# A change to a kernel

A Trainium2 kernel in raw Bass. Each change is traced through the code before it is run; then its result is given, and at the end why.

## The inputs

The reference program's inputs, by name, type and shape:

~~~text
x: float32 [3125, 256]
src: int32 [103125]
dst: int32 [103125]
edge_attr_8: float32 [103125, 8]
edge_weight: float32 [103125]
L0_gnn_Wq: float32 [256, 256]
L0_gnn_Wk: float32 [256, 256]
L0_gnn_Wv: float32 [256, 256]
L0_gnn_Wo: float32 [256, 256]
L0_ffn_router_w1: float32 [256, 128]
L0_ffn_router_b1: float32 [128]
L0_ffn_router_w2: float32 [128, 6]
L0_ffn_router_b2: float32 [6]
L0_ffn_expert_w1: float32 [6, 256, 256]
L0_ffn_expert_b1: float32 [6, 256]
L0_ffn_expert_w2: float32 [6, 256, 256]
L0_ffn_expert_b2: float32 [6, 256]
L0_ffn_expert_w3: float32 [6, 256, 256]
L0_ffn_expert_b3: float32 [6, 256]
L1_gnn_weight: float32 [256, 256]
L1_gnn_attn_l: float32 [4, 64]
L1_gnn_attn_r: float32 [4, 64]
L1_ffn_Wr: float32 [256, 8]
L1_ffn_br: float32 [8]
L1_ffn_W1: float32 [8, 256, 256]
L1_ffn_b1: float32 [8, 256]
L1_ffn_g1: float32 [8, 256]
L1_ffn_be1: float32 [8, 256]
L1_ffn_m1: float32 [8, 256]
L1_ffn_v1: float32 [8, 256]
L1_ffn_W2: float32 [8, 256, 256]
L1_ffn_b2: float32 [8, 256]
L1_ffn_g2: float32 [8, 256]
L1_ffn_be2: float32 [8, 256]
L1_ffn_m2: float32 [8, 256]
L1_ffn_v2: float32 [8, 256]
L1_ffn_Wo: float32 [8, 256, 256]
L1_ffn_bo: float32 [8, 256]
L2_gnn_W: float32 [2, 128, 256]
L2_gnn_b: float32 [2, 128]
L2_gnn_a: float32 [2, 256]
L2_ffn_weight: float32 [256, 256]
L2_ffn_bias: float32 [256]
L3_gnn_W: float32 [256, 256]
L3_gnn_b: float32 [256]
L3_ffn_gamma: float32 [256]
L3_ffn_beta: float32 [256]
L3_ffn_Wr: float32 [256, 8]
L3_ffn_br: float32 [8]
L3_ffn_W1: float32 [8, 256, 512]
L3_ffn_b1: float32 [8, 512]
L3_ffn_W2: float32 [8, 512, 256]
L3_ffn_b2: float32 [8, 256]
~~~

## The kernel

This version passes the check below. Parts that the changes do not touch are left out, as marked.

~~~python
import concourse.bass as bass
from concourse import mybir
from contextlib import ExitStack
fp32 = mybir.dt.float32
i32 = mybir.dt.int32
bf16 = mybir.dt.bfloat16
ALU = mybir.AluOpType
ACT = mybir.ActivationFunctionType
AX = mybir.AxisListType
P = 128
N = 3125
F = 256
# ... lines 13 to 26 left out
    def sem(self, name):
        self.sems.append(self.nc.alloc_semaphore(f"{self.name}_{name}"))
        return self.sems[-1]
# ... lines 30 to 36 left out
def rows_at(ap):
    return bass.IndirectOffsetOnAxis(ap=ap, axis=0)
# ... lines 39 to 274 left out
        before = s.sb("before", [P, Ex, Ex])
# ... lines 276 to 605 left out
def sparse_moe_phase(nc, name, ident_dram, before_dram, x_dram, out_dram, sorted_dram, router, gate, w1, act_1, b1,
# ... lines 607 to 616 left out
    with ExitStack() as ctx:
# ... lines 618 to 777 left out
        with nc.Block() as block:
# ... lines 779 to 839 left out
            def _(pool):
# ... lines 841 to 852 left out
                def wait_apart(sem, value):
                    pool.wait_ge(sem, value)
                    pool.sem_inc(pool_waited, 1)
                for g in range(GROUPS):
                    wait_apart(place_ready, g + 1)
                    for t in range(g * GROUP, (g + 1) * GROUP):
                        for c in range(2):
                            pool.indirect_dma_start(out=sorted_dram, in_=xn[:, t, :], in_offset=None,
                                                    out_offset=rows_at(place_i[:, c, t:t + 1])).then_inc(scattered, 16)
                wait_apart(plan_ready, 1)
                wait_apart(base_stored, 16 * GROUPS)
                with pool.Fori(0, block_total(pool) + 1) as j:
                    wait_apart(ys_ready, j + 1)
                    for c in range(2):
                        pool.indirect_dma_start(out=out_dram, in_=ys[:, c, :], in_offset=None,
                                                out_offset=rows_at(target[:, c:c + 1]), compute_op=ALU.add,
# ... lines 869 to 1173 left out
                    dve.scalar_tensor_tensor(x[:, j, :], value[:], 0.0, x[:, j, :], ALU.max, ALU.add)
                    dve.drain().then_inc(base_ready, 1)
                if slab:
                    dve.wait_ge(slab_bias_loaded, 16)
                    for j in range(TILES):
                        take_slab(j)
                        g = j // GROUP - 1
                        if g >= 0 and j % GROUP == 1:
                            choose(g)
                        elif g >= 0 and j % GROUP == 2:
                            put(g)
                        elif j % GROUP == GROUP - 1:
                            norm(j // GROUP)
                    choose(GROUPS - 1)
                    put(GROUPS - 1)
                else:
                    for step in range(GROUPS + 2):
                        if step < GROUPS:
                            norm(step)
                        if step > 1:
                            put(step - 2)
                        if 0 < step <= GROUPS:
                            choose(step - 1)
                plan()
                def copy_turned(b):
                    dve.wait_ge(xs_turned, b + 2)
                    dve.tensor_copy(xT[:].rearrange("p k n -> p (k n)"), pX[:, 0:2 * PAIR]).then_inc(xs_ready, 1)
                    dve.tensor_copy(side[:], xs[:, :, F:ROW]).then_inc(xs_read, 1)
                    dve.drain()
                def share_out(j):
                    dve.wait_ge(ys_stored, j * 32 + 16)
                    dve.tensor_copy(target[:], aimed[:])
                    for a in range(2):
                        dve.tensor_scalar(ys[:, a, :], plain[:, a, :], part[:, a, 0:1], None, ALU.mult)
                    dve.drain().then_inc(ys_ready, 1)
                def weigh(e):
                    number_of = side[:, :, TARGET_ROW - F]
                    dve.tensor_scalar(outside[:], number_of, 0.0, beyond[:, 0:1], ALU.is_equal, ALU.mult)
                    dve.tensor_scalar(inside[:], number_of, -1.0, float(NP - 1), ALU.mult, ALU.add)
                    dve.tensor_scalar(is_first[:], side[:, :, CHOICE - F:CHOICE - F + 1], float(e), None, ALU.is_equal)
                    dve.drain()
                    dve.tensor_tensor(aimed[:], inside[:], outside[:], ALU.add)
                    dve.tensor_tensor(part[:], is_first[:], side[:, :, AHEAD - F:AHEAD - F + 1], ALU.mult)
                    dve.drain()
                    dve.tensor_tensor(part[:], part[:], side[:, :, SHARE - F:SHARE - F + 1], ALU.add)
                    dve.drain()
                def run(e, b):
                    share_out(b)
                    weigh(e)
                    copy_turned(b + 1)
                    for a in range(2):
                        dve.wait_ge(out_product, b * 2 + (a + 1))
                        dve.tensor_tensor(plain[:, a, :], pX[:, (a + 1) * 512:(a + 1) * 512 + F], bc[:, e, :], ALU.add)\
                            .then_inc(plain_ready, 1)
                    dve.drain()
                dve.memset(plain[:], 0.0)
                dve.memset(part[:], 0.0)
                dve.tensor_scalar(aimed[:], beyond[:, 0:1].to_broadcast([P, 2]), float(NP - 1), None, ALU.add)
                dve.drain()
                dve.wait_ge(weights_loaded, 16 * len(weights))
                copy_turned(0)
                blocks_of(dve, run)
                share_out(block_total(dve))
def ffn0(nc, a, x, out, by_expert):
    p = "L0_ffn_"
    sparse_moe_phase(nc, "ffn0", a["ident"], a["before"], x, out, by_expert[0:6 * REGION, :],
                     (a[p + "router_w1"], a[p + "router_b1"], a[p + "router_w2"], a[p + "router_b2"]),
                     "softmax_top2_softmax", a[p + "expert_w1"], ACT.Relu, a[p + "expert_b1"],
                     a[p + "expert_w2"], a[p + "expert_b2"], a[p + "expert_w3"], a[p + "expert_b3"])
def ffn1(nc, a, x, out):
    p = "L1_ffn_"
    moe_phase(nc, "ffn1", a["ident"], x, out, (a[p + "Wr"], a[p + "br"]), "softmax", a[p + "W1"],
              [(ACT.Relu, *(a[p + n + str(i)] for n in ("b", "g", "be", "m", "v"))) for i in (1, 2)],
              a[p + "W2"], a[p + "Wo"], a[p + "bo"])
def ffn3(nc, a, x, slab, out, by_expert):
    p = "L3_ffn_"
    sparse_moe_phase(nc, "ffn3", a["ident"], a["before"], x, out, by_expert, (a[p + "Wr"], a[p + "br"]),
                     "top2_softmax", a[p + "W1"], ACT.Gelu, a[p + "b1"], None, None, a[p + "W2"], a[p + "b2"],
                     inner_norm=(a[p + "gamma"], a[p + "beta"]), slab=slab)
R = 8
SETS = 4
SLOTS = 64
MAIN = SLOTS // R
ALL_TILES = TILES + 3
N_EXTRA, EXTRA_BASE = 0, 1
NODE, START, DEGREE, TARGET = 0, 1, 2, 3
EDGE_ROWS = -(-E // P)
BUCKETS = P
HEADS = 8
HD = F // HEADS
MSG = HEADS * (HD + 1)
STATE = MSG + HEADS
EDGE = 1 + HEADS
BIG = 1e30
SCALE = float(HD) ** 0.5
ALL_BODIES = TILES * MAIN + 2 * SETS + SETS
def find_edges(nc, s, perm, edges_dram, edges):
    slot = s.sb("edge_slot", [P, SLOTS])
    degree = s.sb("edge_degree", [P, TILES])
    pen = s.sb("edge_pen", [P, GROUP, SLOTS])
    slot_set = s.sem("edge_slot_set")
    edges_loaded = [s.sem(f"edges_loaded{g}") for g in range(GROUPS)]
    def gather(pool):
        pool.iota(slot[:], [[1, SLOTS]], base=0, channel_multiplier=0, allow_small_or_imprecise_dtypes=True)\
            .then_inc(slot_set, 1)
        for k in range(TILES):
            pool.indirect_dma_start(out=edges[:, k].rearrange("p s c -> p (s c)"), out_offset=None, in_=edges_dram,
                                    in_offset=rows_at(perm[:, k, START:START + 1])).then_inc(edges_loaded[k // GROUP], 16)
    def compute(dve, g):
        if g == 0:
            dve.tensor_copy(degree[:], perm[:, 0:TILES, DEGREE])
            dve.wait_ge(slot_set, 1)
            dve.drain()
        mine = slice(g * GROUP, (g + 1) * GROUP)
        dve.tensor_tensor(pen[:], slot[:].rearrange("p (a s) -> p a s", a=1).to_broadcast([P, GROUP, SLOTS]),
                          degree[:, mine].rearrange("p (t a) -> p t a", a=1).to_broadcast([P, GROUP, SLOTS]), ALU.is_ge)
        dve.drain()
        dve.tensor_scalar(pen[:], pen[:], -BIG, None, ALU.mult)
        dve.drain()
        dve.wait_ge(edges_loaded[g], 16 * GROUP)
        bias = edges[:].bitcast(fp32)[:, mine, :, 1:EDGE]
        dve.tensor_tensor(bias, bias, pen[:].rearrange("p t (s a) -> p t s a", a=1).to_broadcast([P, GROUP, SLOTS, HEADS]),
                          ALU.add)
        dve.drain()
    return gather, compute
def front_phase(nc, name, a, ends_dram, keys_dram, order_dram, perm, counts, natural, place, main_bodies, edges, kv_dram,
                q_dram):
    with ExitStack() as ctx:
        s = Scope(nc, ctx, name)
        before = s.sb("before", [P, P])
        ones = s.sb("ones", [P, P])
        apart = s.sb("apart", [P, P])
        shift = s.sb("shift", [P, P])
        corner = s.sb("corner", [P, P])
        ends = s.sb("ends", [P, EDGE_ROWS], i32)
        endsf = s.sb("endsf", [P, EDGE_ROWS])
        under = s.sb("under", [P, EDGE_ROWS], bf16)
        node = s.sb("node", [P, ALL_TILES], i32)
        nodef = s.sb("nodef", [P, TILES])
        rowf = s.sb("rowf", [P, TILES])
        row = s.sb("row", [P, TILES], i32)
        keyf = s.sb("keyf", [P, GROUP, P])
        below = s.sb("below", [P, GROUP, P])
        within = s.sb("within", [P, TILES])
        start = s.sb("start", [P, TILES + 1])
        deg = s.sb("deg", [P, TILES])
        bucket = s.sb("bucket", [P, TILES])
        iota_bucket = s.sb("iota_bucket", [P, BUCKETS])
        hot = s.sb("hot", [P, BUCKETS, TILES])
        again = s.sb("again", [P, BUCKETS, TILES])
        run = s.sb("run", [P, BUCKETS, TILES])
        keys = run[:].bitcast(i32).rearrange("p b k -> p (b k)").rearrange("p (k b) -> p k b", b=P)
        mine = s.sb("mine", [P, BUCKETS])
        total = s.sb("total", [P, BUCKETS])
        offset = s.sb("offset", [P, BUCKETS])
        rankf = s.sb("rankf", [P, TILES])
        onesf = s.sb("onesf", [P, BUCKETS])
        record = s.sb("record", [P, TILES, 4], i32)
        spare = s.sb("spare", [P, 3, 4], i32)
        degf = s.sb("degf", [P, TILES])
        most = s.sb("most", [P, TILES])
        bodies = s.sb("bodies", [P, ALL_TILES], i32)
        workf = s.sb("workf", [P, ALL_TILES])
        sumf = s.sb("sumf", [P, ALL_TILES])
        ident = s.sb("ident", [P, P])
        w = s.sb("w", [P, 2, 3 * F])
# ... lines 1340 to 1380 left out
        with nc.Block() as block:
# ... lines 1382 to 1398 left out
            def _(pool):
# ... lines 1400 to 1411 left out
                for k in range(TILES):
                    if k % GROUP == 0:
                        pool.wait_ge(row_ready, k // GROUP + 1)
                    pool.indirect_dma_start(out=keys[:, k, :], out_offset=None, in_=keys_dram,
                                            in_offset=rows_at(row[:, k:k + 1])).then_inc(keys_loaded[k // GROUP], 16)
                for k in range(TILES):
                    if k % GROUP == 0:
                        pool.wait_ge(place_ready, k // GROUP + 1)
                    pool.indirect_dma_start(out=order_dram, in_=record[:, k, :], in_offset=None,
                                            out_offset=rows_at(place[:, k:k + 1])).then_inc(scattered, 16)
# ... lines 1422 to 1511 left out
            def _(dve):
# ... lines 1513 to 1588 left out
                dve.drain()
                dve.tensor_tensor(offset[:], offset[:], p_count[:, 0:BUCKETS], ALU.add)
                dve.drain()
                for g in range(GROUPS):
                    of = run[:, :, tiles_of(g)]
                    dve.tensor_tensor(of, of, offset[:].rearrange("p (b a) -> p b a", a=1).to_broadcast([P, BUCKETS, GROUP]),
                                      ALU.add)
                    dve.drain()
                    dve.tensor_tensor(of, of, hot[:, :, tiles_of(g)], ALU.mult)
                    dve.drain()
                    dve.tensor_reduce(rankf[:, tiles_of(g)], of.rearrange("p b k -> p k b"), AX.X, ALU.add)
                    dve.drain()
                    dve.tensor_copy(place[:, tiles_of(g)], rankf[:, tiles_of(g)])
                    dve.drain().then_inc(place_ready, 1)
                for k in range(3):
                    dve.tensor_copy(perm[:, TILES + k, NODE:NODE + 1], node[:, 0:1])
                    dve.tensor_copy(perm[:, TILES + k, START:TARGET], spare[:, k, START:TARGET])
                    dve.tensor_copy(perm[:, TILES + k, TARGET:TARGET + 1], node[:, TILES:TILES + 1])
                measure(3)
                scale(3)
                measure(4)
                dve.wait_ge(perm_loaded, 16)
                dve.tensor_copy(degf[:], perm[:, 0:TILES, DEGREE]).then_inc(degf_ready, 1)
                dve.wait_ge(most_ready, 1)
                dve.memset(workf[:], 1.0)
                dve.drain()
                dve.tensor_scalar(workf[:, 0:TILES], most[:], float(R - 1), float(R), ALU.add, ALU.max)
                dve.drain()
                dve.tensor_scalar(workf[:, TILES:ALL_TILES], workf[:, TILES:ALL_TILES], float(R - 1), None, ALU.add)
                dve.drain()
                dve.tensor_copy(bodies[:], workf[:])
                dve.drain()
                dve.tensor_scalar(bodies[:], bodies[:], R.bit_length() - 1, None, ALU.logical_shift_right)
                dve.drain()
                table = counts[:].rearrange("p (k c) -> p k c", c=2)
                dve.tensor_scalar(main_bodies[:], bodies[:, 0:TILES], float(MAIN), None, ALU.min)
                dve.tensor_scalar(table[:, :, N_EXTRA], bodies[0:1, :], float(MAIN), 0.0, ALU.subtract, ALU.max)
                dve.drain()
                dve.tensor_copy(workf[0:1, :], table[:, :, N_EXTRA])
                dve.drain()
                dve.tensor_tensor_scan(sumf[0:1, :], onesf[0:1, 0:ALL_TILES], workf[0:1, :], 0.0, ALU.mult, ALU.add)
                dve.drain()
                dve.tensor_tensor(sumf[0:1, :], sumf[0:1, :], workf[0:1, :], ALU.subtract)
                dve.drain()
                dve.tensor_copy(table[:, :, EXTRA_BASE], sumf[0:1, :])
                dve.drain().then_inc(done, 1)
                dve.wait_ge(done, 1)
                scale(4)
                for g in range(GROUPS):
                    mark_unused(dve, g)
def attention_phase(nc, name, a, perm, main_bodies, edges, kv_dram, q_dram, state_dram):
    with ExitStack() as ctx:
        s = Scope(nc, ctx, name)
        q = s.sb("q", [P, TILES, F])
        all_got = s.sb("got", [P, SETS, R, 2 * F])
        got = [all_got[:, k] for k in range(SETS)]
        index = [s.sb(f"index{k}", [P, R], i32) for k in range(SETS)]
        prod = [s.sb(f"prod{v}", [P, R, HEADS, HD + 1]) for v in range(2)]
        msg = [s.sb(f"msg{v}", [P, R + 1, HEADS, HD + 1]) for v in range(2)]
        score = [s.sb(f"score{v}", [P, R + 1, HEADS]) for v in range(2)]
        peak = [s.sb(f"peak{v}", [P, HEADS]) for v in range(2)]
        keep = [s.sb(f"keep{v}", [P, HEADS]) for v in range(2)]
        out = [s.sb(f"out{v}", [P, STATE]) for v in range(2)]
        ident = s.sb("ident", [P, P])
        number = s.sb("number", [P, ALL_BODIES])
        ones = s.sb("ones", [P, TILES])
        ends = s.sb("ends", [P, TILES])
        past = all_got[:].rearrange("p s r f -> p (s r f)")[:, 0:ALL_BODIES * TILES]\
            .rearrange("p (b t) -> p b t", t=TILES)
        tile = s.sb("tile", [P, ALL_BODIES])
        turn = s.sb("turn", [P, ALL_BODIES])
        first = s.sb("first", [P, ALL_BODIES])
        tile_of = s.sb("tile_of", [P, ALL_BODIES], i32)
        piece_of = s.sb("piece_of", [P, ALL_BODIES], i32)
        groups = s.sb("groups", [P, 1], i32)
        p_msg = [s.ps(f"p_msg{v}", [P, 512]) for v in range(2)]
        p_weight = [s.ps(f"p_weight{v}", [P, 512]) for v in range(2)]
        p_q = [s.ps(f"p_q{v}", [P, 512]) for v in range(2)]
        const_loaded = s.sem("const_loaded")
        number_set = s.sem("number_set")
        plan_ready = s.sem("plan_ready")
        q_loaded = s.sem("q_loaded")
        index_ready = s.sem("index_ready")
        gathered = [s.sem(f"gathered{k}") for k in range(SETS)]
        released = [s.sem(f"released{k}") for k in range(SETS)]
        pool_waited = s.sem("pool_waited")
        staged = s.sem("staged")
        shifted = s.sem("shifted")
        weights_ready = s.sem("weights_ready")
        keep_ready = s.sem("keep_ready")
        messages_ready = s.sem("messages_ready")
        summed = s.sem("summed")
        out_ready = s.sem("out_ready")
        stored = s.sem("stored")
        all_stored = s.sem("all_stored")
        bias = edges[:].bitcast(fp32).rearrange("p t s c -> p (t s) c")
        source = edges[:].rearrange("p t s c -> p (t s) c")
        def group_count(eng):
            return eng.value_load(groups[0:1, 0:1], min_val=1, max_val=TILES * MAIN // SETS)
        with nc.Block() as block:
            @block.sync
            def _(sp):
                sp.dma_start(ident[:], a["ident"]).then_inc(const_loaded, 16)
                sp.wait_ge(plan_ready, 1)
                with sp.Fori(0, group_count(sp)) as g:
                    for k in range(SETS):
                        b = g * SETS + k
                        t = sp.value_load(tile_of[0:1, bass.ds(b, 1)], min_val=0, max_val=TILES)
                        sp.wait_ge(out_ready, b + 3)
                        sp.wait_ge(stored, 16 * b + 32)
                        sp.dma_start(state_dram[bass.ds(t * P, P), :], out[k % 2][:]).then_inc(stored, 16)
                sp.wait_ge(stored, group_count(sp) * (16 * SETS) + 32)
                sp.sem_inc(all_stored, 1)
            @block.gpsimd
            def _(pool):
                pool.iota(number[:], [[1, ALL_BODIES]], base=0, channel_multiplier=0, allow_small_or_imprecise_dtypes=True)
                pool.drain().then_inc(number_set, 1)
                for k in range(SETS):
                    pool.sem_inc(released[k], 1)
                pool.sem_inc(out_ready, 1)
                pool.sem_inc(stored, 32)
                for k in range(TILES):
                    pool.indirect_dma_start(out=q[:, k, :], out_offset=None, in_=q_dram,
                                            in_offset=rows_at(perm[:, k, NODE:NODE + 1])).then_inc(q_loaded, 16)
                def wait_apart(sem, value):
                    pool.wait_ge(sem, value)
                    pool.sem_inc(pool_waited, 1)
                wait_apart(plan_ready, 1)
                with pool.Fori(0, group_count(pool)) as g:
                    for k in range(SETS):
# ... lines 1719 to 1724 stand in the diff
            def _(act):
                def piece(b):
                    return act.value_load(piece_of[0:1, bass.ds(b, 1)], min_val=0, max_val=TILES * MAIN - 1)
                def find_index(b, k):
                    at = piece(b)
                    act.activation(index[k][:], source[:, bass.ds(at * R, R), 0], ACT.Copy).then_inc(index_ready, 1)
                def stage(b, v):
                    at = piece(b)
                    act.activation(p_q[v][:, 0:F].rearrange("p (a n) -> p a n", a=1), q[:, bass.ds(at // MAIN, 1), :],
                                   ACT.Copy, scale=SCALE)
                    act.activation(prod[v][:, :, :, HD], bias[:, bass.ds(at * R, R), 1:EDGE], ACT.Copy).then_inc(staged, 1)
                def copy_sum(v):
                    act.activation(out[v][:, 0:MSG], p_msg[v][:, 0:MSG], ACT.Copy).then_inc(out_ready, 1)
                act.wait_ge(plan_ready, 1)
                for k in range(SETS):
                    find_index(k, k)
                act.wait_ge(q_loaded, 16 * TILES)
                stage(0, 0)
                with act.Fori(0, group_count(act)) as g:
                    for k in range(SETS):
                        b, v = g * SETS + k, k % 2
                        act.wait_ge(shifted, b + 1)
                        act.activation(p_weight[v][:, 0:R * HEADS], score[v][:, 0:R, :].rearrange("p r h -> p (r h)"),
                                       ACT.Exp).then_inc(weights_ready, 1)
                        act.activation(score[1 - v][:, R, :], peak[v][:], ACT.Identity, bias=first[:, bass.ds(b + 1, 1)])
                        act.activation(keep[v][:], score[v][:, R, :], ACT.Exp)
                        act.activation(msg[v][:, 0:R, :, HD], score[v][:, 0:R, :], ACT.Exp).then_inc(keep_ready, 1)
                        act.wait_ge(stored, 16 * b + 16)
                        act.activation(out[v][:, MSG:STATE], peak[v][:], ACT.Copy)
                        stage(b + 1, 1 - v)
                        find_index(b + SETS, k)
                        act.wait_ge(messages_ready, b + 1)
                        copy_sum(1 - v)
                act.wait_ge(summed, group_count(act) * SETS + 1)
                copy_sum((SETS - 1) % 2)
            @block.tensor
            def _(pe):
                pe.wait_ge(const_loaded, 16)
                pe.wait_ge(plan_ready, 1)
                with pe.Fori(0, group_count(pe)) as g:
                    for k in range(SETS):
                        b, v = g * SETS + k, k % 2
                        pe.wait_ge(messages_ready, b + 1)
                        pe.wait_ge(out_ready, b + 1)
                        for r in range(R + 1):
                            last = nc.tensor.matmul(p_msg[v][:, 0:MSG], ident[:],
                                                    msg[v][:, r].rearrange("p h d -> p (h d)"),
                                                    start=(r == 0), stop=(r == R))
                        last.then_inc(summed, 1)
            @block.vector
            def _(dve):
                def over(ap, shape, pattern, **kw):
                    return ap.rearrange(pattern, **kw).to_broadcast(shape)
                def plan():
                    every = [P, ALL_BODIES, TILES]
                    dve.memset(ones[:], 1.0)
                    dve.memset(score[0][:, R, :], -BIG)
                    dve.memset(p_msg[1][:, 0:MSG], 0.0)
                    dve.drain().then_inc(summed, 1)
                    dve.tensor_tensor_scan(ends[:], ones[:], main_bodies[:], 0.0, ALU.mult, ALU.add)
                    dve.drain()
                    dve.wait_ge(number_set, 1)
                    dve.tensor_scalar(groups[:], ends[:, TILES - 1:TILES], float(SETS - 1), None, ALU.add)
                    dve.tensor_tensor(past[:], over(number[:], every, "p (b a) -> p b a", a=1),
                                      over(ends[:], every, "p (a t) -> p a t", a=1), ALU.is_ge)
                    dve.drain()
                    dve.tensor_scalar(groups[:], groups[:], SETS.bit_length() - 1, None, ALU.logical_shift_right)
                    dve.tensor_reduce(tile[:], past[:], AX.X, ALU.add)
                    dve.drain()
                    dve.tensor_tensor(past[:], past[:], over(main_bodies[:], every, "p (a t) -> p a t", a=1), ALU.mult)
                    dve.drain()
                    dve.tensor_reduce(turn[:], past[:], AX.X, ALU.add)
                    dve.drain()
                    dve.tensor_tensor(turn[:], number[:], turn[:], ALU.subtract)
                    dve.drain()
                    dve.tensor_scalar(first[:], turn[:], 0.0, -BIG, ALU.is_equal, ALU.mult)
                    dve.scalar_tensor_tensor(turn[:], tile[:], float(MAIN), turn[:], ALU.mult, ALU.add)
                    dve.drain()
                    dve.tensor_scalar(piece_of[:], turn[:], float(TILES * MAIN - 1), None, ALU.min)
                    dve.tensor_copy(tile_of[:], tile[:])
                    dve.drain().then_inc(plan_ready, 1)
                plan()
                with dve.Fori(0, group_count(dve)) as g:
                    for k in range(SETS):
                        b, v = g * SETS + k, k % 2
                        keys = got[k][:, :, 0:F].rearrange("p r (h d) -> p r h d", h=HEADS)
                        values = got[k][:, :, F:2 * F].rearrange("p r (h d) -> p r h d", h=HEADS)
                        wide = [P, R, HEADS, HD]
                        dve.wait_ge(gathered[k], g * (16 * R) + 16 * R)
                        dve.wait_ge(staged, b + 1)
                        dve.tensor_tensor(prod[v][:, :, :, 0:HD], keys,
                                          over(p_q[v][:, 0:F], wide, "p (a h d) -> p a h d", a=1, h=HEADS), ALU.mult)
                        dve.drain()
                        dve.tensor_reduce(score[v][:, 0:R, :].rearrange("p r h -> p (r h)"),
                                          prod[v][:].rearrange("p r h d -> p (r h) d"), AX.X, ALU.add)
                        dve.drain()
                        dve.tensor_reduce(peak[v][:], score[v][:].rearrange("p r h -> p h r"), AX.X, ALU.max)
                        dve.drain()
                        dve.tensor_tensor(score[v][:], score[v][:], over(peak[v][:], [P, R + 1, HEADS], "p (a h) -> p a h", a=1),
                                          ALU.subtract).then_inc(shifted, 1)
                        dve.wait_ge(weights_ready, b + 1)
                        dve.tensor_tensor(msg[v][:, 0:R, :, 0:HD], values,
                                          over(p_weight[v][:, 0:R * HEADS], wide, "p (r h a) -> p r h a", h=HEADS, a=1),
                                          ALU.mult).then_inc(released[k], 1)
                        dve.wait_ge(keep_ready, b + 1)
                        dve.wait_ge(summed, b + 1)
                        dve.tensor_tensor(msg[v][:, R, :, :], p_msg[1 - v][:, 0:MSG].rearrange("p (h d) -> p h d", h=HEADS),
                                          over(keep[v][:], [P, HEADS, HD + 1], "p (h a) -> p h a", a=1), ALU.mult)
                        dve.drain().then_inc(messages_ready, 1)
def overflow_phase(nc, name, perm, counts, edges_dram, kv_dram, q_dram, state_dram):
    with ExitStack() as ctx:
        s = Scope(nc, ctx, name)
        record = s.sb("record", [P, 4], i32)
        own = s.sb("own", [P, F])
        state = s.sb("state", [P, STATE])
        edgef = s.sb("edgef", [P, 1])
        endf = s.sb("endf", [P, 1])
        edge = s.sb("edge", [P, 1], i32)
        taken = s.sb("taken", [P, 1])
        pen = s.sb("pen", [P, 1])
        one_edge = s.sb("one_edge", [P, EDGE], i32)
        row = s.sb("row", [P, 2 * F])
        prod = s.sb("prod", [P, F])
        score = s.sb("score", [P, 2, HEADS])
        top = s.sb("top", [P, HEADS])
        weight = s.sb("weight", [P, 2, HEADS])
        record_ready = s.sem("record_ready")
        own_loaded = s.sem("own_loaded")
        state_loaded = s.sem("state_loaded")
        edge_ready = s.sem("edge_ready")
        edge_loaded = s.sem("edge_loaded")
        row_loaded = s.sem("row_loaded")
        shifted = s.sem("shifted")
        weight_ready = s.sem("weight_ready")
        tile_done = s.sem("tile_done")
        stored = s.sem("stored")
        pool_waited = s.sem("pool_waited")
        def slots(eng, body):
            total = eng.value_load(counts[0:1, (ALL_TILES - 1) * 2 + EXTRA_BASE:(ALL_TILES - 1) * 2 + EXTRA_BASE + 1],
                                   min_val=0, max_val=E)
            with eng.If(total > 0):
                with eng.Fori(0, TILES) as t:
                    n = eng.value_load(counts[0:1, bass.ds(t * 2 + N_EXTRA, 1)], min_val=0, max_val=E)
                    base = eng.value_load(counts[0:1, bass.ds(t * 2 + EXTRA_BASE, 1)], min_val=0, max_val=E)
                    with eng.If(n > 0):
                        body(t, n, base)
        with nc.Block() as block:
            @block.gpsimd
            def _(pool):
                def tile(t, n, base):
                    pool.wait_ge(record_ready, t + 1)
                    pool.sem_inc(pool_waited, 1)
                    pool.indirect_dma_start(out=own[:], out_offset=None, in_=q_dram,
                                            in_offset=rows_at(record[:, NODE:NODE + 1])).then_inc(own_loaded, 16)
                    pool.dma_start(state[:], state_dram[bass.ds(t * P, P), :]).then_inc(state_loaded, 16)
                    with pool.Fori(0, n * R) as i:
                        at = base * R + i + 1
                        pool.wait_ge(edge_ready, at)
                        pool.sem_inc(pool_waited, 1)
                        pool.indirect_dma_start(out=one_edge[:], out_offset=None, in_=edges_dram,
                                                in_offset=rows_at(edge[:, 0:1])).then_inc(edge_loaded, 16)
                        pool.wait_ge(edge_loaded, at * 16)
                        pool.sem_inc(pool_waited, 1)
                        pool.indirect_dma_start(out=row[:], out_offset=None, in_=kv_dram,
                                                in_offset=rows_at(one_edge[:, 0:1])).then_inc(row_loaded, 16)
                    pool.wait_ge(tile_done, t + 1)
                    pool.sem_inc(pool_waited, 1)
                    pool.dma_start(state_dram[bass.ds(t * P, P), :], state[:]).then_inc(stored, 16)
                    pool.wait_ge(stored, t * 16 + 16)
                slots(pool, tile)
            @block.scalar
            def _(act):
                def tile(t, n, base):
                    with act.Fori(0, n * R) as i:
                        at = base * R + i + 1
# ... lines 1900 to 1904 left out
            def _(dve):
# ... lines 1906 to 1909 left out
                def tile(t, n, base):
# ... lines 1911 to 1920 left out
                    with dve.Fori(0, n * R) as i:
                        at = base * R + i + 1
# ... lines 1923 to 1955 left out
def own_rows(nc, s, loaded, state_dram, place, natural):
# ... lines 1957 to 1959 left out
    def gather(pool):
        for k in range(TILES):
            pool.indirect_dma_start(out=raw[:, k, :], out_offset=None, in_=state_dram[0:NP, :],
                                    in_offset=rows_at(place[:, k:k + 1])).then_inc(loaded[k // GROUP], 16)
# ... lines 1964 to 1981 left out
def find_slots(nc, s, natural, links_dram, slots):
# ... lines 1983 to 1991 left out
    def gather(pool):
        pool.iota(slot[:], [[1, SLOTS]], base=0, channel_multiplier=0, allow_small_or_imprecise_dtypes=True)\
            .then_inc(slot_set, 1)
        for k in range(TILES):
            pool.indirect_dma_start(out=link[:, k].rearrange("p s c -> p (s c)"), out_offset=None, in_=links_dram,
                                    in_offset=rows_at(natural[:, k, 0:1])).then_inc(link_loaded, 16)
# ... lines 1998 to 2021 left out
def table_phase(nc, name, a, slots, count_rows, weight_slabs, xt_dram, left, right_rows):
# ... lines 2023 to 2029 left out
    with ExitStack() as ctx:
# ... lines 2031 to 2070 left out
        with nc.Block() as block:
# ... lines 2072 to 2088 left out
            def _(pool):
# ... lines 2090 to 2096 left out
                for k in range(TILES):
                    for to, at in ((left, left_at), (right_rows, right_at)):
                        pool.indirect_dma_start(out=to[:, k, :], out_offset=None, in_=xt_dram,
                                                in_offset=rows_at(at[:, k:k + 1])).then_inc(neighbours_loaded, 16)
# ... lines 2101 to 2182 left out
def spill_phase(nc, name, perm, counts, src_dram, weight_dram, count_table, weight_table):
    with ExitStack() as ctx:
# ... lines 2185 to 2206 left out
        def rows_at(ap):
            return bass.IndirectOffsetOnAxis(ap=ap, axis=0)
# ... lines 2209 to 2218 left out
        with nc.Block() as block:
            @block.gpsimd
            def _(pool):
                def tile(t, n, base):
                    with pool.Fori(0, n * R) as i:
                        at = base * R + i + 1
                        pool.wait_ge(edge_ready, at)
                        pool.sem_inc(pool_waited, 1)
                        pool.indirect_dma_start(out=source[:], out_offset=None, in_=src_dram,
                                                in_offset=rows_at(edge[:, 0:1])).then_inc(source_loaded, 16)
                        pool.indirect_dma_start(out=weight[:], out_offset=None, in_=weight_dram,
                                                in_offset=rows_at(edge[:, 0:1])).then_inc(weight_loaded, 16)
                        pool.wait_ge(cells_ready, at)
                        pool.sem_inc(pool_waited, 1)
                        pool.indirect_dma_start(out=count_table, in_=taken[:], in_offset=None,
                                                out_offset=rows_at(cell_count[:, 0:1]), compute_op=ALU.add)\
                            .then_inc(count_added, 16)
                        pool.indirect_dma_start(out=weight_table, in_=weight[:], in_offset=None,
                                                out_offset=rows_at(cell_weight[:, 0:1]), compute_op=ALU.add)\
# ... lines 2238 to 2242 left out
            def _(dve):
                def tile(t, n, base):
# ... lines 2245 to 2259 left out
                    with dve.Fori(0, n * R) as i:
                        at = base * R + i + 1
# ... lines 2262 to 2522 left out
def build_program(nc, a, out):
# ... lines 2524 to 2539 left out
    with nc.sbuf_tensor("perm", [P, ALL_TILES, 4], i32) as perm, \
            nc.sbuf_tensor("counts", [1, ALL_TILES * 2], i32) as counts, \
            nc.sbuf_tensor("main_bodies", [P, TILES], fp32) as main_bodies, \
            nc.sbuf_tensor("place", [P, TILES], i32) as place, \
            nc.sbuf_tensor("natural", [P, TILES, 2], i32) as natural:
# ... lines 2545 to 2611 left out
~~~

## The check

Each version is built for the chip and then run in the instruction-level simulator with its race detector on. The run must end, and the outputs must be finite and agree with the reference within bounds. A version can fail by a data race, a semaphore race, a deadlock, NaN or inf, wrong values, a read of memory that it has not written, or a refusal by the build. The simulator fills memory that was never written with NaN and refuses most reads of bytes that still belong to an earlier tile. The race detector takes semaphore waits and drains, with what follows from them, as order. Queue order serves between TensorE's matmuls and transposes, except in the row-tile case below; on another engine it does not order a compute instruction's write after an earlier compute instruction's read, whatever the distance. It also counts as data races, when nothing orders them, two engines on one PSUM bank and 32-partition quadrant, reads included; two matmuls from different row tiles of one tiling mode into one bank and quadrant; and two Pool instructions in which different Q7 cores both read or both write the same 16 partitions, the cores being counted from each operand's start partition. A wait on an engine's compute instruction covers its earlier compute instructions. Most reads of SBUF or PSUM bytes last written under another tensor's name are refused, padding included.

## Change 1, to the kernel above

~~~diff
--- before.py
+++ after.py
@@ -1719,6 +1719,8 @@
                         wait_apart(index_ready, g * SETS + (k + 1))
                         wait_apart(released[k], g + 1)
                         for r in range(R):
+                            if k > 0:
+                                wait_apart(gathered[k - 1], g * (16 * R) + 16 * (r + 1))
                             pool.indirect_dma_start(out=got[k][:, r, :], out_offset=None, in_=kv_dram,
                                                     in_offset=rows_at(index[k][:, r:r + 1])).then_inc(gathered[k], 16)
             @block.scalar
~~~

### Trace

1. The diff has one hunk, in the pool block of `attention_phase`. Inside `for r in range(R)`, for `k > 0`, it adds `wait_apart(gathered[k - 1], g * (16 * R) + 16 * (r + 1))` ahead of each indirect gather. It touches semaphores `gathered[0]` to `gathered[2]` and `pool_waited`. No buffer, bank, shape or index changes.

2. Arithmetic of the threshold. R = 8 and SETS = 4. For g = 0, k = 1 the eight waits ask `gathered[0]` for 16, 32, ..., 128. For g = 5, k = 3 they ask `gathered[2]` for 640 + 16 = 656 up to 768. Every value is a multiple of 16. After trip g, `gathered[k-1]` has received (g + 1) * 128, so no threshold exceeds what has been issued.

3. Can this deadlock? At trip g and set k, pool has already issued all eight gathers of set k - 1 in the same trip, because the Python loop over `k` is unrolled in order. Those gathers were issued behind `index_ready` and `released[k-1]`, which had already passed. Their completion needs no further instruction, since DMA engines do not wait on semaphores. Then 128 more arrives without pool's help, and the wait ends. On the last trip the same holds, and set 0 gains no wait. No cycle appears.

4. Effect on other engines. DVE waits `dve.wait_ge(gathered[k], g * (16 * R) + 16 * R)`, which is the whole trip's total. Pool's lateness only delays it. DVE at set k - 1 needs `gathered[k-1]` full, and that does not depend on set k's gathers. ACT's `find_index(b + SETS, k)` comes after `shifted` for body b, hence after the DVE gather wait, so the index reuse is still guarded. The `got[k]` write still follows `released[k]`. The data paths keep all their waits.

5. Is `pool_waited` harmed? `wait_apart` adds `pool.sem_inc(pool_waited, 1)` after each wait. In the printed block nothing waits on `pool_waited`; it only gets incremented, by pool alone. The added count is 3 * 8 = 24 per trip. No threshold depends on it, so this closes.

6. Which increments can meet the new wait? Take g = 0. Set 0 issues, with no wait between them, eight gathers `got[0][:, 0, :]` to `got[0][:, 7, :]`, each with `.then_inc(gathered[0], 16)`. Then k = 1, r = 0 waits for `gathered[0] >= 16`. Up to eight DMAs are in flight on that one semaphore.

7. Does the Pool queue make gather 0 finish first? The Trainium skill's page "DMA: Bandwidth & Descriptors" states that completion is not FIFO per issuing engine, and that two DMAs in flight sharing one semaphore can let an intermediate threshold pass on a mixture of their engine completions. So 16 may come from gather 0, from gather 3, or from single counts of several. At r = 6 the threshold 112 is likewise below the 128 outstanding, and the missing 16 may belong to any of the eight.

8. Does r = 7 differ? Its threshold 128 is the full sum, and no further increment of `gathered[0]` can be issued before pool's next trip, so that wait is determinate. Only r = 0 to 6 are partial. A middle trip, g = 5, k = 2: `gathered[1]` stood at 640 when the eight gathers were issued (`released[1] >= 6` follows the DVE wait for 640), then the wait for 656 meets the same ambiguity.

9. Do other waits in the printed code stand in the same position? ACT waits `q_loaded` at 16 * TILES, the total. `edges_loaded` and `keys_loaded` are split per group, with `edges_loaded[g]` awaited at 16 * GROUP, again a total. `sp` waits `stored` at 16 * b + 32 before each store, so only one store is outstanding. In `overflow_phase` each gather is awaited before the next. The new waits at r below 7 are the ones that stop inside a batch.

10. Could the ambiguity be harmless because pool reads nothing of `got[k-1]` afterwards? The protected data is untouched: the gather after the wait writes `got[k]`, guarded by `released[k]`. So wrong values or a data race do not follow. The check, however, counts a wait that different increments can meet as a semaphore race in itself, whatever the wait guards.

11. Weighing: no deadlock, no new access to memory, no illegal operand. Waiting on a semaphore with a register expression is already done by pool. The fault is the partial threshold on `gathered[k - 1]`, first met at g = 0, k = 1, r = 0, with eight unordered gathers outstanding. The forecast is a semaphore race; the remaining doubt is whether the detector treats one Pool queue's completions as ordered.

Verdict before the run: it fails with a semaphore race (chance of passing: 13 in 100).

### Result

The version failed with a semaphore race.

~~~text
SemaphoreRace: Pool (I-1298) waits for semaphore $105 gnn0_gathered0 >= 16, which can be met by Pool (I-1265) (incremented it to 16) and also by Pool (I-1286) (incremented it to 128): on hardware the wait may pass after either.
~~~

## Trying a fix

Steps 6 and 7 found this fault: I-1298 is the wait at `k = 1`, `r = 0`, for `gathered0 >= 16`; I-1265 and I-1286, reaching 16 and 128, are set 0's first and eighth gathers. Only the full 128 per trip is determinate, so the wait must ask for that.

~~~diff
--- before.py
+++ after.py
@@ -1719,7 +1719,7 @@
                         wait_apart(index_ready, g * SETS + (k + 1))
                         wait_apart(released[k], g + 1)
+                        if k > 0:
+                            wait_apart(gathered[k - 1], g * (16 * R) + 16 * R)
                         for r in range(R):
-                            if k > 0:
-                                wait_apart(gathered[k - 1], g * (16 * R) + 16 * (r + 1))
                             pool.indirect_dma_start(out=got[k][:, r, :], out_offset=None, in_=kv_dram,
                                                     in_offset=rows_at(index[k][:, r:r + 1])).then_inc(gathered[k], 16)
~~~

One wait per set now asks for all eight gathers of the previous set, the total that the vector block already awaits. Every later increment of `gathered[k - 1]` is issued after this wait on the same queue. Each gather still follows its counterpart. No deadlock is expected, because the eight gathers are issued before the wait and complete without further instructions. `pool_waited` gains 3 per trip instead of 24. The remaining risk is a second fault in later phases that the first one hid. Chance of passing: 94 in 100.

The patched version passed the check.

The run confirms that awaiting the whole batch closes the race and that the first fault hid no second one from this check; the patched version was not run on a chip. It adds more order than the change asked for: no gather of set `k` can now overlap the last gathers of set `k - 1`, and the pacing by `r` is gone. That the wait "must ask for that" is too strong: a semaphore of its own for each row `r` would also name one transfer and would keep that pacing (not run). "One wait per set" holds for three of the four sets, by `if k > 0`.

## Why change 1 failed

The deciding rule is that a wait can fail to name one transfer when an increment that it does not count is ordered neither after the wait nor after the increments that it counts; set 0's eight gathers have no such order among them. The Trainium skill's DMA page gives the reason: completion is not FIFO, and DMAs that share a semaphore can fill an intermediate threshold between them. The kernel before the change had the same shared semaphore, but DVE waited only for the full `g * (16 * R) + 16 * R`.

On a chip the wait could pass early, but it guards no data: DVE still awaits the full count and `released[k]` still guards the overwrite. By the code, outputs would not be harmed (not run).

The trace in hindsight. Steps 6 to 8 decided it. Step 9 goes beyond the printed code in "In `overflow_phase` each gather is awaited before the next": of the gathers, pool's printed lines await directly only `one_edge`, through `edge_loaded`. Whether `edge_ready` comes after waits for the `own` and `row` gathers stands in left-out lines. This did not touch the finding. The failing run settles step 11's doubt: for this wait, the increments of gathers issued on one Pool queue are not taken as ordered.

To carry over. When a wait is added on a semaphore that several increments share, check that each increment its threshold does not count is ordered after the wait or after the increments that it counts; a multiple of 16 alone does not identify one transfer, and the check can refuse such a wait even when no data depends on it.
